# A change to a kernel

A Trainium2 kernel in raw Bass. Each change is traced through the code before it is run; then its result is given, and at the end why.

## The inputs

From the reference program:

~~~python
kernel_name = 'mk_flamingo_gated_d1_seqx_r4_5e74d6'
~~~

The reference program's inputs, by name, type and shape:

~~~text
x: float32 [4, 512, 512]
ctx_2048: float32 [4, 512, 512]
g_xattn: float32 [1]
g_ffn: float32 [1]
L0_xattn_w: float32 [512]
L0_xattn_u: float32 [512]
L0_ffn_ln1_w: float32 [512]
L0_ffn_ln2_w: float32 [512]
L0_ffn_Wq: float32 [512, 512]
L0_ffn_Wk: float32 [512, 512]
L0_ffn_Wv: float32 [512, 512]
L0_ffn_Wo: float32 [512, 512]
L0_ffn_A: float32 [512, 16]
L0_ffn_B: float32 [16, 2048]
L0_ffn_W_in_base: float32 [2048, 512]
L0_ffn_W_up_base: float32 [2048, 512]
L0_ffn_W_down: float32 [512, 2048]
~~~

## The kernel

This version passes the check below. Parts that the changes do not touch are left out, as marked.

~~~python
from contextlib import ExitStack
import numpy as np
import concourse.bass as bass
import concourse.mybir as mybir
F32, F32R, BF16 = mybir.dt.float32, mybir.dt.float32r, mybir.dt.bfloat16
ALU, ACT, AX = mybir.AluOpType, mybir.ActivationFunctionType, mybir.AxisListType
NB, T, D = 4, 512, 512
FF, R, H = 2048, 16, 16
HD = D // H
P = 128
TB, DB = T // P, D // P
NF = FF // P
G = H // 4
VW = 32
GA = H * R + R
LN_EPS, RMS_EPS = 1e-5, 1e-6
MASKED = -1e30
SM_SCALE = float(1.0 / np.sqrt(np.float32(HD)))
# ... lines 19 to 42 stand in the diff
def flamingo_layer(nc, x, ctxT, w4, u4, gates, ln1, ln2, wqT, wkT, wv, wo, a4, b_mod, w_gu, w_down, out):
    es = ExitStack()
    with es:
        top = [nc.sbuf_base + (-nc.sbuf_base) % 64]
        def place(name, shape, dt, at=None):
            size = int(np.prod(shape[1:])) * (2 if dt == BF16 else 4)
            size += -size % 64
            off = top[0] if at is None else at[0]
            if at is None:
                top[0] += size
            else:
                at[0] += size
                assert at[0] <= at[1], name
            return nc.alloc_sbuf_tensor_at(name, shape, dt, offset=off)
        def region(size):
            at = top[0]
            top[0] += size
            return [at, at + size]
        def sem(name):
            return es.enter_context(nc.semaphore(name))
        ident = place("ident", [P, P], F32)
# ... lines 64 to 69 stand in the diff
        gates_sb = place("gates_sb", [P, 2], F32)
        ln1_sb = place("ln1_sb", [P, DB], F32)
        ln2_sb = place("ln2_sb", [P, DB], F32)
        a_sb = place("a_sb", [P, DB, R], F32)
        neg_wp = place("neg_wp", [P, DB], F32)
# ... lines 75 to 81 left out
        minus_half = place("minus_half", [P, TB], F32)
        wq_s = [place(f"wq_{n}", [P, DB, D], F32R) for n in ("hi", "lo")]
        wk_s = [place(f"wk_{n}", [P, DB, D], F32R) for n in ("hi", "lo")]
        ga_s = [place(f"ga_{n}", [P, DB, GA], F32R) for n in ("hi", "lo")]
        b_s = place("b_s", [5 * R, FF], F32R)
        v_aug = place("v_aug", [P, TB, H, VW], F32)
        k_st = [place(f"k_st{i}", [P, 4, T], F32R) for i in range(3)]
        base_at = region(8192)
        raw_b = place("raw_b", [5 * R, FF], F32, list(base_at))
        base = place("base", [P, TB, D], F32, base_at)
        h_at = region(16384)
        first_at = list(h_at)
        h_s = [place(f"h_{n}", [P, DB, T], F32R, h_at) for n in ("hi", "lo")]
        raw_gu = [place(f"raw_gu{i}", [P, 2 * D], F32) for i in range(2)]
        raw_d = [place(f"raw_d{i}", [P, D], F32) for i in range(2)]
# ... lines 97 to 114 left out
        mx = place("mx", [P, TB, 4], F32)
# ... lines 116 to 125 left out
        tcols = place("tcols", [P, TB, 5 * R], F32)
        t_s = place("t_s", [5 * R, T], F32R)
# ... lines 128 to 139 left out
        gu_s = [[place(f"gu{i}_{n}", [P, 2 * D], F32R, r2) for n in ("hi", "lo")] for i in range(2)]
        wd_s = [[place(f"wd{i}_{n}", [P, D], F32R, r2) for n in ("hi", "lo")] for i in range(2)]
        r1 = region(45056)
        r1a = list(r1)
        q_st = [place(f"q_st{i}", [P, 4, T], F32R, r1a) for i in range(3)]
        e_row = [place("e_row0", [P, 4, 1280], F32, r1a), place("e_row1", [P, 4, 1280], F32, e_at)]
        vT = place("vT", [P, DB, T], F32, r1)
        kexp = [place(f"kexp{i}", [P, T], F32, r1 if i < 2 else first_at) for i in range(4)]
        kv = [place(f"kv{i}", [P, T], F32, r1 if i < 2 else first_at) for i in range(4)]
        p_run = place("p_run", [P, T + 1], F32, r1)
        q_run = place("q_run", [P, T + 1], F32, r1)
        yT = place("yT", [P, DB, T], F32, r1)
        r1s = list(r1)
        raw_wo = place("raw_wo", [P, DB, D], F32, r1s)
        woa = place("woa", [P, DB, 4 * R], F32, r1s)
        th = place("th", [P, T], F32, r1)
        gsil = place("gsil", [P, T], F32, r1)
        prod = place("prod", [P, T], F32, r1)
        act_s = [[place(f"act{i}_{n}", [P, T], F32R, r1) for n in ("hi", "lo")] for i in range(2)]
        assert top[0] <= nc.sbuf_usable_end, (top[0], nc.sbuf_usable_end)
        ps = es.enter_context(nc.psum_tensor("ps", [P, 8, 512], F32))
        TPB = 7
        w_ld, woa_ld, b_ld = sem("w_ld"), sem("woa_ld"), sem("b_ld")
        small_ld, x_ld, v_ld = sem("small_ld"), sem("x_ld"), sem("v_ld")
        gu_ld = [sem(f"gu_ld{i}") for i in range(2)]
        d_ld = [sem(f"d_ld{i}") for i in range(2)]
        rep_ld = [sem(f"rep_ld{i}") for i in range(G)]
        nm_ld = [sem(f"nm_ld{i}") for i in range(G)]
        base_free = sem("base_free")
        const_rdy, prep_rdy, pool_own = sem("const_rdy"), sem("prep_rdy"), sem("pool_own")
        decay_rdy, ones_rdy = sem("decay_rdy"), sem("ones_rdy")
        woa_ps, ga_ps, woa_sb, wscaled, wsplit_hi, wsplit_lo, ga_hi, ga_lo = (sem(n) for n in (
            "woa_ps", "ga_ps", "woa_sb", "wscaled", "wsplit_hi", "wsplit_lo", "ga_hi", "ga_lo"))
        stats1, rstd1, xn_rdy, xnT_ps, kt_rdy, kexp_rdy, kv_rdy, recip_rdy, yT_rdy, yT_ps, x1_rdy = (sem(n) for n in (
            "stats1", "rstd1", "xn_rdy", "xnT_ps", "kt_rdy", "kexp_rdy", "kv_rdy", "recip_rdy", "yT_rdy", "yT_ps", "x1_rdy"))
        stats2, rstd2, ms2, rms2, hn_rdy, base_rdy, hnT_ps, hn_hi, hn_lo, h_hi, h_lo = (sem(n) for n in (
# ... lines 176 to 186 stand in the diff
        k_of = lambda cb, first: kexp[cb if first else cb % 2][:]
        kv_of = lambda cb, first: kv[cb if first else cb % 2][:]
        block = es.enter_context(nc.Block())
        @block.sync
        def _(sp):
# ... lines 192 to 197 left out
            def load_d(f):
                sp.dma_start(raw_d[f % 2][:], w_down[blk(f), :]).then_inc(d_ld[f % 2], 16)
# ... lines 200 to 209 left out
            for row in (0, 2 * R, 4 * R):
                sp.dma_start(raw_b[row:row + R, :], b_mod).then_inc(b_ld, 16)
# ... lines 212 to 214 left out
            def batch(b, last):
                def replicate(g):
                    sp.wait_ge(qk_hi, b * 8 * G + 8 * g + 4)
                    sp.dma_start(f32(q_st[g % 3][64:96, :, :]), f32(q_st[g % 3][0:32, :, :])).then_inc(rep_ld[g], 16)
                    sp.wait_ge(qk_hi, b * 8 * G + 8 * g + 8)
                    sp.dma_start(f32(k_st[g % 3][32:64, :, :]), f32(k_st[g % 3][0:32, :, :])).then_inc(rep_ld[g], 16)
                def maxima(g):
                    sp.wait_ge(nmrow_rdy, b * G + g + 1)
                    for c in range(2):
                        sp.dma_start(f32(q_st[g % 3][96 + c:97 + c, :, :]), f32(nmrow[4 * c:4 * c + 4, :])).then_inc(nm_ld[g], 16)
# ... lines 225 to 232 left out
                if not last:
                    sp.wait_ge(pv_ps, (b + 1) * G)
                    load_x(b + 1)
                for f in (2, 3):
                    sp.wait_ge(gu_lo, b * NF + f - 1)
                    load_gu(f)
                sp.wait_ge(wd_lo, b * NF + 1)
# ... lines 240 to 242 left out
                for f in range(NF):
                    if f + 4 < NF + 2 and not (last and f + 4 >= NF):
                        sp.wait_ge(gu_lo, b * NF + f + 3)
                        load_gu((f + 4) % NF)
                    if f + 3 < NF + 2 and not (last and f + 3 >= NF):
                        sp.wait_ge(wd_lo, b * NF + f + 2)
                        load_d((f + 3) % NF)
                for tb in range(TB):
                    sp.wait_ge(fin_rdy, b * TB + tb + 1)
                    sp.dma_start(out[bass.ds(b, 1), blk(tb), :].rearrange("o p d -> (o p) d"), base[:, tb, :]).then_inc(base_free, 16)
# ... lines 253 to 255 left out
            sp.wait_ge(base_free, 64 * (NB + 1))
        @block.gpsimd
        def _(pool):
            pool.memset(b_clear := f32(raw_b[:]), 0.0).then_inc(const_rdy, 1)
            pool.memset(ident[:], 0.0).then_inc(pool_own, 1)
            pool.memset(mask_qk[:], 0.0).then_inc(pool_own, 1)
            pool.memset(mask_kq[:], 0.0).then_inc(pool_own, 1)
            pool.memset(minus_half[:], -0.5).then_inc(const_rdy, 1)
            pool.wait_ge(pool_own, 3)
            pool.affine_select(out=ident[:], in_=ident[:], compare_op=ALU.not_equal, fill=1.0, base=0,
                               pattern=[[-1, P]], channel_multiplier=1).then_inc(pool_own, 1)
            pool.affine_select(out=mask_qk[:], in_=mask_qk[:], compare_op=ALU.is_ge, fill=MASKED, base=0,
                               pattern=[[-1, P]], channel_multiplier=1).then_inc(const_rdy, 1)
            pool.affine_select(out=mask_kq[:], in_=mask_kq[:], compare_op=ALU.is_ge, fill=MASKED, base=0,
                               pattern=[[1, P]], channel_multiplier=-1).then_inc(const_rdy, 1)
            pool.iota(steps[:], [[1, T]], base=0, channel_multiplier=0,
                      allow_small_or_imprecise_dtypes=True).then_inc(const_rdy, 1)
            pool.wait_ge(pool_own, 4)
            pool.tensor_copy(identb[:], ident[:]).then_inc(const_rdy, 1)
            pool.memset(v_aug[:], 0.0).then_inc(pool_own, 1)
            pool.wait_ge(pool_own, 5)
            pool.memset(v_aug[:, :, :, R:R + 1], 1.0).then_inc(const_rdy, 1)
            pool.memset(tcols[:], 0.0).then_inc(const_rdy, 1)
            def rstd_of_x(n):
                pool.wait_ge(stats1, n + 1)
                pool.tensor_tensor(rstd[:], var_eps[:], minus_half[:], ALU.pow).then_inc(rstd1, 1)
            def weigh_values(n, cb, first=False):
# ... lines 283 to 285 left out
                pool.tensor_tensor(kv_of(cb, first), k_of(cb, first), vT[:, cb, :], ALU.mult).then_inc(kv_rdy, 1)
            def product(n, cb, first=False):
                pool.wait_ge(recip_rdy, n * DB + cb + 1)
                pool.tensor_tensor(yT[:, cb, :], kv_of(cb, first), k_of(cb, first), ALU.mult).then_inc(yT_rdy, 1)
            def scales_of_x1(n):
                pool.wait_ge(stats2, n + 1)
                pool.tensor_tensor(rstdb[:], var_epsb[:], minus_half[:], ALU.pow).then_inc(rstd2, 1)
                pool.wait_ge(ms2, n + 1)
                pool.tensor_tensor(rms[:], ms_eps[:], minus_half[:], ALU.pow).then_inc(rms2, 1)
            def low_gu(b, f):
                pool.wait_ge(gu_hi, b * NF + f + 1)
                pool.tensor_tensor(gu_s[f % 2][1][:], raw_gu[f % 2][:], f32(gu_s[f % 2][0][:]), ALU.subtract).then_inc(gu_lo, 1)
# ... lines 298 to 303 stand in the diff
                pool.memset(f32(k_st[i][96:98, :, :]), 1.0).then_inc(ones_rdy, 1)
            pool.wait_ge(ones_rdy, 3)
            for cb in range(DB):
                weigh_values(0, cb, True)
            for cb in range(DB):
# ... lines 309 to 311 left out
                product(0, cb, True)
            scales_of_x1(0)
            pool.wait_ge(wsplit_hi, 2 * DB + 1)
            pool.wait_ge(rms2, 1)
# ... lines 316 to 323 stand in the diff
                        low_gu(b, f + 2)
                    if f + 1 < NF:
                        low_d(b, f + 1)
                    if not last:
# ... lines 328 to 340 left out
        def _(act):
# ... lines 342 to 359 left out
            act.activation(b_s[:], raw_b[:], ACT.Copy).then_inc(wsplit_hi, 1)
            act.wait_ge(ga_ps, 1)
            for db in range(DB):
                act.activation(ga_s[0][:, db, 0:H * R], ps[:, 2 + db // 2, 256 * (db % 2):256 * (db % 2) + 256], ACT.Copy,
                               scale=ln1_sb[:, db:db + 1])
                act.activation(ga_s[0][:, db, H * R:GA], a_sb[:, db, :], ACT.Copy, scale=ln2_sb[:, db:db + 1]).then_inc(ga_hi, 1)
            def normed(n):
# ... lines 367 to 369 left out
                for db in H_ORDER:
                    act.wait_ge(hn_lo, n * DB + db + 1)
                    act.activation(h_s[0][:, db, :], ps[:, HB[db], :], ACT.Copy, scale=ln2_sb[:, db:db + 1]).then_inc(h_hi, 1)
            normed(0)
            def split_gu(b, f):
                act.wait_ge(gu_ld[f % 2], (b * NF + f - f % 2) * 8 + 16)
                if f >= 2:
                    act.wait_ge(up_ps, b * NF + f - 1)
                act.activation(gu_s[f % 2][0][:], raw_gu[f % 2][:], ACT.Copy).then_inc(gu_hi, 1)
# ... lines 379 to 385 stand in the diff
                    act.wait_ge(qk_ps, b * 2 * G + 2 * g + i + 1)
                    if g >= 3 and i == 0:
                        act.wait_ge(st_ps, b * STEPS + 6 * (g - 2))
                    for j in range(4):
                        act.activation((q_st, k_st)[i][g % 3][0:32, j, :], ps[quad(j), 4 + i, :], ACT.Copy).then_inc(qk_hi, 1)
                def values(tb):
                    act.wait_ge(va_ps, b * TB + tb + 1)
                    bank = VALUE_BANK[tb]
                    act.activation(v_aug[:, tb, :, 0:R], ps[:, bank, 0:H * R].rearrange("p (h r) -> p h r", r=R), ACT.Copy)
                    act.activation(h_a[:, tb, :], ps[:, bank, H * R:GA], ACT.Copy).then_inc(va_sb, 1)
                def exps(m):
                    g, s, pr = m // 6, m % 6 // 2, m % 2
                    act.wait_ge(st_ps, b * STEPS + m + 1)
                    if m == 6:
                        act.wait_ge(base_rdy, b + 1)
                    if m % 6 == 0 and g >= 2:
                        act.wait_ge(pv_ps, b * G + g - 1)
                    at, width = ST_E[s]
                    act.activation(e_row[g % 2][:, 2 * pr:2 * pr + 2, at:at + width], ps[:, st_bank(m):st_bank(m) + 2, 0:width],
                                   ACT.Exp, scale=SM_SCALE).then_inc(exp_rdy, 1)
                def weighted(g):
                    act.wait_ge(pv_ps, b * G + g + 1)
                    if g >= 1:
                        act.wait_ge(pvT_ps, b * G + g)
                    act.activation(pvs[:], ps[:, 6, :], ACT.Copy).then_inc(pvs_rdy, 1)
# ... lines 411 to 414 left out
                for n in range(STEPS + LAG):
                    m = n - LAG
                    if m >= 0:
                        exps(m)
                    if n in ROUND_AT:
                        qk_round(*ROUND_AT[n])
                    for tb, at in VALUE_AT.items():
                        if n == at + 1:
                            values(tb)
                    if m >= 6 and m % 6 == 0:
                        weighted(m // 6 - 1)
                    if n in (STEPS - 4, STEPS - 2):
                        split_gu(b, (n - STEPS + 4) // 2)
                weighted(G - 1)
                split_d(b, 0)
                act.wait_ge(modsum_rdy, b + 1)
                act.activation(modt[:], modsum[:], ACT.Tanh).then_inc(modt_rdy, 1)
                for f in range(NF):
                    act.wait_ge(gate_ps, b * NF + f + 1)
# ... lines 434 to 440 stand in the diff
                    if f + 1 < NF:
                        split_d(b, f + 1)
                    if not last and f in KEYS_AT:
                        kexp_step(b + 1, KEYS_AT.index(f))
# ... lines 445 to 450 left out
        def _(dve):
            own = {"base": 0, "n": 0}
            def mine(op):
                own["n"] += 1
                op.then_inc(dve_own, 1)
            def settled():
                dve.wait_ge(dve_own, own["base"] + own["n"])
            dve.wait_ge(small_ld, 80)
            mine(dve.tensor_scalar(neg_wp[:], w_sb[:], 0.0, -1.0, ALU.max, ALU.mult))
            mine(dve.tensor_scalar(w_minus[:], w_sb[:], 0.0, None, ALU.min))
            settled()
            mine(dve.tensor_tensor(bonus[:], u_sb[:], neg_wp[:], ALU.subtract))
            settled()
            mine(dve.tensor_scalar(bonus[:], bonus[:], BONUS_LOW, None, ALU.max))
            settled()
            dve.tensor_scalar(shift[:], bonus[:], 0.0, SHIFT_LOW, ALU.min, ALU.max).then_inc(prep_rdy, 1)
            def moments(stats, mean, var):
                settled()
# ... lines 469 to 477 left out
            def norm1(n, first):
# ... lines 479 to 483 left out
                dve.tensor_scalar(var_eps[:], var[:], LN_EPS, None, ALU.add).then_inc(stats1, 1)
# ... lines 485 to 492 left out
            def keys(n, cb, first, bank=TPB):
                dve.wait_ge(xnT_ps, n * DB + cb + 1)
                if cb == 0 and not first:
                    dve.wait_ge(pv_ps, n * G)
                if cb >= 2 and not first:
                    dve.wait_ge(yT_rdy, n * DB + cb - 1)
                dve.scalar_tensor_tensor(k_of(cb, first), steps[:], neg_wp[:, cb:cb + 1], ps[:, bank, :],
                                         ALU.mult, ALU.add).then_inc(kt_rdy, 1)
# ... lines 501 to 512 left out
            def recips(n, cb, half=None, first=False):
                settled()
                at = slice(0, T) if half is None else slice(half * T // 2, (half + 1) * T // 2)
# ... lines 516 to 520 left out
            def residual1(n, tb, bank=TPB):
                dve.wait_ge(yT_ps, n * TB + tb + 1)
                dve.scalar_tensor_tensor(x_sb[:, tb, :], ps[:, bank, :], gate_t[:, 0:1], x_sb[:, tb, :],
                                         ALU.mult, ALU.add).then_inc(x1_rdy, 1)
                dve.wait_ge(x1_rdy, n * TB + tb + 1)
                mine(dve.bn_stats(bn6b[:, tb, :], x_sb[:, tb, :]))
            def norm2(n):
                moments(bn6b, meanb, varb)
                dve.tensor_scalar(var_epsb[:], varb[:], LN_EPS, None, ALU.add).then_inc(stats2, 1)
# ... lines 530 to 534 left out
                dve.tensor_scalar(ms_eps[:], vr[:], RMS_EPS, None, ALU.add).then_inc(ms2, 1)
# ... lines 536 to 554 left out
            for cb in range(DB):
                scans(0, cb, True)
                recips(0, cb, None, True)
                if cb == 0:
                    mine(dve.memset(woa[:], 0.0))
                    dve.wait_ge(woa_ps, 1)
                    settled()
                    for j in range(4):
                        op = dve.tensor_copy(woa[quad(j), :, R * j:R * j + R], ps[quad(j), 0, 0:DB * R].rearrange("p (t r) -> p t r", r=R))
                    op.then_inc(woa_sb, 1)
            dve.wait_ge(ga_hi, DB)
            for db in range(DB):
                dve.scalar_tensor_tensor(ga_s[1][:, db, 0:H * R], ps[:, 2 + db // 2, 256 * (db % 2):256 * (db % 2) + 256],
                                         ln1_sb[:, db:db + 1], f32(ga_s[0][:, db, 0:H * R]), ALU.mult, ALU.subtract)
                dve.scalar_tensor_tensor(ga_s[1][:, db, H * R:GA], a_sb[:, db, :], ln2_sb[:, db:db + 1],
                                         f32(ga_s[0][:, db, H * R:GA]), ALU.mult, ALU.subtract).then_inc(ga_lo, 1)
# ... lines 571 to 574 left out
            def normed(n):
                for db in range(DB):
                    dve.wait_ge(hn_hi, n * DB + db + 1)
                    dve.tensor_tensor(hn_s[1][:, db, :], ps[:, HB[db], :], f32(hn_s[0][:, db, :]), ALU.subtract).then_inc(hn_lo, 1)
                for i, db in enumerate(H_ORDER):
                    dve.wait_ge(h_hi, n * DB + i + 1)
# ... lines 581 to 588 stand in the diff
            def make_base(b):
                dve.wait_ge(base_free, 64 * (b + 1))
                for tb in range(TB):
                    op = dve.tensor_scalar(base[:, tb, :], x_sb[:, tb, :], base_mul[:, tb:tb + 1], base_add[:, tb:tb + 1],
                                           ALU.mult, ALU.add)
                op.then_inc(base_rdy, 1)
            def batch(b, last):
                own["base"], own["n"] = own_prologue + b * DVE_OWN_PER_BATCH, 0
                def qk_low(g, i, heads=range(4)):
                    st, at = ((q_st, 32), (k_st, 64))[i]
                    for j in heads:
                        dve.wait_ge(qk_hi, b * 8 * G + 8 * g + 4 * i + j + 1)
                        op = dve.tensor_tensor(st[g % 3][at:at + 32, j, :], ps[quad(j), 4 + i, :], f32(st[g % 3][0:32, j, :]), ALU.subtract)
                    if 3 in heads:
# ... lines 603 to 616 stand in the diff
                def minus_max_rows(g):
                    dve.wait_ge(nm_ps, b * G + g + 1)
                    if g >= 1:
                        dve.wait_ge(nm_ld[g - 1], 32 * (b + 1))
                    dve.tensor_copy(nmrow[:], ps[0:8, TPB, :]).then_inc(nmrow_rdy, 1)
                def weighted(g):
                    dve.wait_ge(pvT_ps, b * G + g + 1)
                    pvT = ps[:, TPB, :].rearrange("p (q j c) -> p q j c", q=TB, j=4)
                    mine(dve.reciprocal(rl[:], pvT[:, :, :, R]))
                    settled()
                    for qb in range(TB):
                        op = dve.tensor_tensor(pvn[:, qb, :, :], pvT[:, qb, :, 0:R], rl[:, qb, :].unsqueeze(2).broadcast_to([P, 4, R]), ALU.mult)
                    op.then_inc(pvT_used, 1)
                    dve.wait_ge(pvT_used, b * G + g + 1)
                    mine(dve.reduce_sum(modp[:, g, :, :], pvn[:].rearrange("p q j r -> p q r j"), AX.X))
                qk_low(0, 0)
                qk_low(0, 1)
                for n in range(STEPS + LAG):
                    if n < STEPS:
                        maxima(n)
                    if n % 6 == 5 and n < STEPS:
# ... lines 638 to 650 stand in the diff
                dve.wait_ge(modt_rdy, b + 1)
                mine(dve.scalar_tensor_tensor(t_mod[:], modt[:], MOD_SCALE, h_a[:], ALU.mult, ALU.mult))
                settled()
                dve.tensor_copy(tcols[:, :, 0:R].bitcast(F32R), t_mod[:])
                mine(dve.tensor_copy(tcols[:, :, 4 * R:5 * R].bitcast(F32R), t_mod[:]))
                settled()
                dve.tensor_tensor(tcols[:, :, 2 * R:3 * R], t_mod[:], tcols[:, :, 0:R], ALU.subtract).then_inc(t_rdy, 1)
                dve.wait_ge(tT_ps, b + 1)
                dve.tensor_copy(t_s[:], ps[0:5 * R, TPB, :]).then_inc(tT_rdy, 1)
                for f in range(NF):
# ... lines 661 to 669 stand in the diff
                    dve.wait_ge(act_hi, b * NF + f + 1)
                    dve.tensor_tensor(act_s[f % 2][1][:], prod[:], f32(act_s[f % 2][0][:]), ALU.subtract).then_inc(act_lo, 1)
                    if not last:
                        n = b + 1
                        if f == 0:
# ... lines 675 to 702 left out
        def _(pe):
            def split_matmul(dst, w_hi, w_lo, m_hi, m_lo, start, stop):
                pe.matmul(dst, w_hi, m_hi, start=start, stop=False)
                pe.matmul(dst, w_hi, m_lo, start=False, stop=False)
                return pe.matmul(dst, w_lo, m_hi, start=False, stop=stop)
# ... lines 708 to 736 left out
            for db in range(DB):
                for jt in range(DB):
                    at = 256 * (db % 2) + 4 * R * jt
# ... lines 740 to 748 left out
            def batch(b, last):
                def project(g, i, dbs=range(DB)):
# ... lines 751 to 753 left out
                    elif 0 in dbs:
                        pe.wait_ge(qk_lo, b * 2 * G + 2 * (g - 1) + i + 1)
                    for db in dbs:
                        op = split_matmul(ps[:, 4 + i, :], w[0][:, db, blk(g)], w[1][:, db, blk(g)], hn_s[0][:, db, :], hn_s[1][:, db, :],
                                          db == 0, db == DB - 1)
                    if DB - 1 in dbs:
                        op.then_inc(qk_ps, 1)
                def values(tb):
# ... lines 762 to 765 left out
                    for db in range(DB):
                        op = split_matmul(ps[:, VALUE_BANK[tb], 0:GA], hn_s[0][:, db, blk(tb)], hn_s[1][:, db, blk(tb)],
                                          ga_s[0][:, db, :], ga_s[1][:, db, :], db == 0, db == DB - 1)
                    op.then_inc(va_ps, 1)
                def scores(n):
                    g, s, pr = n // 6, n % 6 // 2, n % 2
# ... lines 772 to 800 stand in the diff
                    if g == 0:
                        pe.wait_ge(va_sb, b * TB + 3)
                    else:
                        pe.wait_ge(nmrow_rdy, b * G + g)
                    if g >= 2:
                        pe.wait_ge(pvT_used, b * G + g - 1)
                    for qb in range(TB):
                        op = pe.transpose(ps[0:8, TPB, blk(qb)], nmc[:, qb, :], ident[:])
# ... lines 809 to 814 stand in the diff
                        pe.wait_ge(pvs_rdy, b * G + g)
                    for kb in range(TB):
                        w = T - kb * P
                        for j in range(4):
                            op = pe.matmul(ps[quad(j), 6, kb * P:T], v_aug[:, kb, 4 * g + j, :], e_row[g % 2][:, j, E_AT[kb]:E_AT[kb] + w],
                                           start=kb == 0, stop=kb == TB - 1)
                    op.then_inc(pv_ps, 1)
                def weighed_T(g):
                    pe.wait_ge(pvs_rdy, b * G + g + 1)
                    pe.wait_ge(nmrow_rdy, b * G + min(g + 2, G))
                    if g == G - 1:
                        pe.wait_ge(pvT_used, b * G + g)
# ... lines 827 to 832 stand in the diff
                pe.wait_ge(ga_lo, DB)
                values(0)
                values(1)
                for n in range(min(PROJ_AT.values()), STEPS + LAG):
                    if 0 <= n < STEPS:
                        scores(n)
                    if n % 6 == 0 and 6 <= n <= STEPS:
                        maxima_T(n // 6 - 1)
                    for g, at in PROJ_AT.items():
                        if at <= n < at + 4:
                            project(g, (n - at) // 2, ((0, 1), (2, 3))[(n - at) % 2])
                    for tb, at in VALUE_AT.items():
# ... lines 845 to 900 stand in the diff
                        rows_y(b + 1, f - Y_AT)
                    if not last and f == NF - 1:
                        pe.wait_ge(prod_rdy, b * NF + f)
                        for db in (0, 1):
                            normed_T(b + 1, db)
                    if f >= 1:
                        down(f - 1)
                if not last:
                    pe.wait_ge(prod_rdy, (b + 1) * NF)
                    for db in (2, 3):
                        normed_T(b + 1, db)
                down(NF - 1)
# ... lines 913 to 915 left out
def kernel(x, ctx_2048, g_xattn, g_ffn, L0_xattn_w, L0_xattn_u, L0_ffn_ln1_w, L0_ffn_ln2_w, L0_ffn_Wq, L0_ffn_Wk,
# ... lines 917 to 920 left out
    col = lambda v: np.ascontiguousarray(a(v).reshape(DB, P).T)
    tiles = lambda m: a(m).reshape(NF, P, DB, P).transpose(0, 3, 2, 1)
    w_gu = np.ascontiguousarray(np.stack([tiles(L0_ffn_W_in_base), tiles(L0_ffn_W_up_base)], axis=2).reshape(NF, P, 2 * D))
# ... lines 924 to 939 left out
~~~

## The check

Each version is built for the chip and then run in the instruction-level simulator with its race detector on. The run must end, and the outputs must be finite and agree with the reference within bounds. A version can fail by a data race, a semaphore race, a deadlock, NaN or inf, wrong values, a read of memory that it has not written, or a refusal by the build. The simulator fills memory that was never written with NaN and refuses most reads of bytes that still belong to an earlier tile.

## Change 1, to the kernel above

~~~diff
--- before.py
+++ after.py
@@ -19,24 +19,24 @@
 MOD_SCALE = 0.1
 BONUS_LOW, SHIFT_LOW = -70.0, -40.0
 DGE_SCRATCH = 1024
-DVE_OWN_PER_BATCH = 62
+DVE_OWN_PER_BATCH = 46
 E_AT = [0, 640, 1024, 512]
 S_STEPS = [[(0, 3)], [(P, 2), (0, 0)], [(0, 1)]]
 ST_STEPS = [[(0, 0)], [(P, 1), (0, 3)], [(0, 2)]]
 ST_E = [(0, 512), (512, 512), (1024, 256)]
 STEPS = 6 * G
-LAG = 9
-PROJ_AT = {1: -2, 2: 4, 3: 11}
-ROUND_AT = {0: (1, 0), 2: (1, 1), 6: (2, 0), 8: (2, 1), 14: (3, 0), 15: (3, 1)}
-LOW_AT = {0: [(1, 0, 0)], 1: [(1, 0, 2)], 2: [(1, 1, 0)], 3: [(1, 1, 2)],
-          6: [(2, 0, 0)], 7: [(2, 0, 2)], 8: [(2, 1, 0)], 9: [(2, 1, 2)],
-          15: [(3, 0, 0)], 16: [(3, 0, 2), (3, 1, 0)], 17: [(3, 1, 2)]}
+LAG = 8
+PROJ_AT = {1: -2, 2: 3, 3: 10}
+ROUND_AT = {0: (1, 0), 2: (1, 1), 5: (2, 0), 7: (2, 1), 13: (3, 0), 14: (3, 1)}
+LOW_AT = {0: [(1, 0, 0)], 1: [(1, 0, 2)], 2: [(1, 1, 0)], 3: [(1, 1, 2)], 5: [(2, 0, 0)], 6: [(2, 0, 2)], 7: [(2, 1, 0)], 8: [(2, 1, 2)], 14: [(3, 0, 0)], 15: [(3, 0, 2), (3, 1, 0)], 16: [(3, 1, 2)]}
+NORM_LAG = LAG + 8
 BASE_AT = 4
 TWO_PAIRS = 17
 VALUE_BANK = [6, 7, 7, 6]
 VALUE_AT = {2: 2, 3: 3}
 HB = [6, 7, 4, 5]
 H_ORDER = [2, 3, 0, 1]
+PE_MASKS_FROM = 18
 st_bank = lambda m: 0 if m >= TWO_PAIRS and m % 2 else 2
 KEYS_AT, SCANS_AT, RECIP_AT = [2, 3, 5, 6], [3, 4, 6, 7], [(3, 4), (5, 5), (6, 7), (8, 8)]
 Y_AT, NORM2_AT = 9, 13
@@ -64,6 +64,7 @@
         identb = place("identb", [P, P], BF16)
         mask_qk = place("mask_qk", [P, P], BF16)
         mask_kq = place("mask_kq", [P, P], BF16)
+        tick = place("tick", [P, TB], F32)
         steps = place("steps", [P, T], F32)
         w_sb = place("w_sb", [P, DB], F32)
         u_sb = place("u_sb", [P, DB], F32)
@@ -176,11 +177,11 @@
             "stats2", "rstd2", "ms2", "rms2", "hn_rdy", "base_rdy", "hnT_ps", "hn_hi", "hn_lo", "h_hi", "h_lo"))
         qk_ps, qk_hi, qk_lo, va_ps, va_sb, s_ps, smax_rdy, nmc_rdy, nm_ps, nmrow_rdy = (sem(n) for n in (
             "qk_ps", "qk_hi", "qk_lo", "va_ps", "va_sb", "s_ps", "smax_rdy", "nmc_rdy", "nm_ps", "nmrow_rdy"))
-        st_ps, exp_rdy, pv_ps, pvs_rdy, pvT_ps, pvT_used, modsum_rdy, modt_rdy, t_rdy, tT_ps, tT_rdy = (sem(n) for n in (
-            "st_ps", "exp_rdy", "pv_ps", "pvs_rdy", "pvT_ps", "pvT_used", "modsum_rdy", "modt_rdy", "t_rdy", "tT_ps", "tT_rdy"))
-        gu_hi, gu_lo, wd_hi, wd_lo, gate_ps, up_ps, down_ps, th_rdy, prod_rdy, act_hi, act_lo, fin_rdy = (sem(n) for n in (
-            "gu_hi", "gu_lo", "wd_hi", "wd_lo", "gate_ps", "up_ps", "down_ps", "th_rdy", "prod_rdy", "act_hi", "act_lo", "fin_rdy"))
-        dve_own = sem("dve_own")
+        st_ps, exp_rdy, masked_rdy, pv_ps, pvs_rdy, pvT_ps, pvT_used, modsum_rdy, modt_rdy, t_rdy, tT_ps, tT_rdy = (sem(n) for n in (
+            "st_ps", "exp_rdy", "masked_rdy", "pv_ps", "pvs_rdy", "pvT_ps", "pvT_used", "modsum_rdy", "modt_rdy", "t_rdy", "tT_ps", "tT_rdy"))
+        gu_hi, gu_lo, wd_hi, wd_lo, gate_ps, up_ps, down_ps, th_rdy, gsil_rdy, prod_rdy, act_hi, act_lo, mlp_ps, fin_rdy = (sem(n) for n in (
+            "gu_hi", "gu_lo", "wd_hi", "wd_lo", "gate_ps", "up_ps", "down_ps", "th_rdy", "gsil_rdy", "prod_rdy", "act_hi", "act_lo", "mlp_ps", "fin_rdy"))
+        dve_own, tick_rdy = sem("dve_own"), sem("tick_rdy")
         f32 = lambda ap: ap.bitcast(F32)
         blk = lambda i: slice(i * P, (i + 1) * P)
         quad = lambda j: slice(32 * j, 32 * j + 32)
@@ -298,6 +299,14 @@
             def low_d(b, f):
                 pool.wait_ge(wd_hi, b * NF + f + 1)
                 pool.tensor_tensor(wd_s[f % 2][1][:], raw_d[f % 2][:], f32(wd_s[f % 2][0][:]), ALU.subtract).then_inc(wd_lo, 1)
+            def causal(b, m):
+                g, s, pr = m // 6, m % 6 // 2, m % 2
+                at, n = ST_E[s][0], len(ST_STEPS[s])
+                pool.wait_ge(exp_rdy, b * STEPS + m + 1)
+                pool.tensor_tensor(tick[:], minus_half[:], minus_half[:], ALU.add).then_inc(tick_rdy, 1)
+                diag = e_row[g % 2][:, 2 * pr:2 * pr + 2, at:at + n * P].rearrange("p h (k c) -> p h k c", c=P)
+                pool.affine_select(out=diag, in_=diag, compare_op=ALU.is_ge, fill=0.0, base=0,
+                                   pattern=[[0, 2], [0, n], [1, P]], channel_multiplier=-1).then_inc(masked_rdy, 1)
             rstd_of_x(0)
             pool.wait_ge(rstd1, 1)
             for i in range(3):
@@ -316,8 +325,11 @@
             pool.tensor_tensor(b_s[4 * R:5 * R, :], raw_b[4 * R:5 * R, :], f32(b_s[4 * R:5 * R, :]), ALU.subtract).then_inc(base_free, 64)
             pool.wait_ge(base_free, 64)
             def batch(b, last):
-                low_gu(b, 0)
-                low_gu(b, 1)
+                for m in range(STEPS):
+                    if m < PE_MASKS_FROM:
+                        causal(b, m)
+                    if m + LAG in (STEPS - 3, STEPS - 1):
+                        low_gu(b, (m + LAG - STEPS + 3) // 2)
                 low_d(b, 0)
                 for f in range(NF):
                     if f + 2 < NF:
@@ -379,7 +391,7 @@
             def split_d(b, f):
                 act.wait_ge(d_ld[f % 2], (b * NF + f - f % 2) * 8 + 16)
                 if f >= 2:
-                    act.wait_ge(down_ps, b * NF + f - 1)
+                    act.wait_ge(down_ps, b * (NF - 1) + f - 1)
                 act.activation(wd_s[f % 2][0][:], raw_d[f % 2][:], ACT.Copy).then_inc(wd_hi, 1)
             def batch(b, last):
                 def qk_round(g, i):
@@ -434,7 +446,7 @@
                     act.activation(th[:], ps[:, 4 + (2 * f) % 3, :], ACT.Tanh, scale=0.5).then_inc(th_rdy, 1)
                     act.wait_ge(prod_rdy, b * NF + f + 1)
                     if f >= 2:
-                        act.wait_ge(down_ps, b * NF + f - 1)
+                        act.wait_ge(down_ps, b * (NF - 1) + f - 1)
                     act.activation(act_s[f % 2][0][:], prod[:], ACT.Copy).then_inc(act_hi, 1)
                     if f + 2 < NF:
                         split_gu(b, f + 2)
@@ -581,8 +593,8 @@
                     dve.scalar_tensor_tensor(h_s[1][:, db, :], ps[:, HB[db], :], ln2_sb[:, db:db + 1], f32(h_s[0][:, db, :]),
                                              ALU.mult, ALU.subtract).then_inc(h_lo, 1)
             def finish(b):
-                dve.wait_ge(down_ps, (b + 1) * NF)
                 for tb in range(TB):
+                    dve.wait_ge(mlp_ps, b * TB + tb + 1)
                     dve.scalar_tensor_tensor(base[:, tb, :], ps[:, tb, :], half_gate[:], base[:, tb, :],
                                              ALU.mult, ALU.add).then_inc(fin_rdy, 1)
             normed(0)
@@ -603,14 +615,18 @@
                         op.then_inc(qk_lo, 1)
                 def maxima(n):
                     g, s, pr = n // 6, n % 6 // 2, n % 2
-                    dve.wait_ge(s_ps, b * STEPS + n + 1)
                     if n % 6 == 0 and g >= 1:
                         dve.wait_ge(nmc_rdy, b * G + g)
-                    for at, qb in S_STEPS[s]:
-                        op = dve.reduce_max(mx[:, qb, 2 * pr:2 * pr + 2], ps[:, 0:2, at:at + (qb + 1) * P], AX.X)
-                    op.then_inc(smax_rdy, 1)
+                    for i in range(2):
+                        j = 2 * pr + i
+                        dve.wait_ge(s_ps, 2 * (b * STEPS + n) + i + 1)
+                        for at, qb in S_STEPS[s]:
+                            op = dve.reduce_max(mx[:, qb, j:j + 1], ps[:, i, at:at + (qb + 1) * P], AX.X)
+                        op.then_inc(smax_rdy, 1)
+                        for lg, li, j0 in LOW_AT.get(n, ()):
+                            qk_low(lg, li, (j0 + i,))
                 def minus_max(g):
-                    dve.wait_ge(smax_rdy, b * STEPS + 6 * g + 6)
+                    dve.wait_ge(smax_rdy, 2 * (b * STEPS + 6 * g + 6))
                     mine(dve.tensor_scalar(nmc[:, :, 0:4].bitcast(F32R), mx[:], -1.0, None, ALU.mult))
                     settled()
                     dve.scalar_tensor_tensor(nmc[:, :, 4:8], mx[:], -1.0, nmc[:, :, 0:4], ALU.mult, ALU.subtract).then_inc(nmc_rdy, 1)
@@ -638,13 +654,10 @@
                         minus_max(n // 6)
                     if n % 6 == 0 and 6 <= n <= STEPS:
                         minus_max_rows(n // 6 - 1)
-                    for g, i, j in LOW_AT.get(n, ()):
-                        qk_low(g, i, (j, j + 1))
                     if n == BASE_AT:
                         make_base(b)
-                    m = n - LAG
-                    if m >= 7 and m % 6 == 1:
-                        weighted(m // 6 - 1)
+                    if n >= NORM_LAG and (n - NORM_LAG) % 6 == 0:
+                        weighted((n - NORM_LAG) // 6)
                 weighted(G - 1)
                 settled()
                 dve.reduce_sum(modsum[:], modp[:].rearrange("p g q r -> p q r g"), AX.X).then_inc(modsum_rdy, 1)
@@ -661,9 +674,9 @@
                     dve.wait_ge(th_rdy, b * NF + f + 1)
                     if f >= 1:
                         dve.wait_ge(prod_rdy, b * NF + f)
-                    mine(dve.scalar_tensor_tensor(gsil[:], th[:], 1.0, ps[:, 4 + (2 * f) % 3, :], ALU.add, ALU.mult))
+                    dve.scalar_tensor_tensor(gsil[:], th[:], 1.0, ps[:, 4 + (2 * f) % 3, :], ALU.add, ALU.mult).then_inc(gsil_rdy, 1)
                     dve.wait_ge(up_ps, b * NF + f + 1)
-                    settled()
+                    dve.wait_ge(gsil_rdy, b * NF + f + 1)
                     if f >= 1:
                         dve.wait_ge(act_lo, b * NF + f)
                     dve.tensor_tensor(prod[:], gsil[:], ps[:, 4 + (2 * f + 1) % 3, :], ALU.mult).then_inc(prod_rdy, 1)
@@ -772,29 +785,31 @@
                     if n % 6 == 0:
                         pe.wait_ge(rep_ld[g], 32 * (b + 1))
                         pe.wait_ge(qk_lo, b * 2 * G + 2 * g + 2)
-                    if n >= 1:
-                        pe.wait_ge(smax_rdy, b * STEPS + n)
                     for i in range(2):
                         j = 2 * pr + i
+                        if n >= 1:
+                            pe.wait_ge(smax_rdy, 2 * (b * STEPS + n) + i - 1)
                         for at, qb in S_STEPS[s]:
                             w = (qb + 1) * P
                             pe.matmul(ps[:, i, at:at + w], q_st[g % 3][0:96, j, blk(qb)], k_st[g % 3][0:96, j, 0:w], start=True, stop=False)
                             op = pe.matmul(ps[:, i, at + w - P:at + w], identb[:], mask_qk[:], start=False, stop=True)
-                    op.then_inc(s_ps, 1)
+                        op.then_inc(s_ps, 1)
                 def scores_T(m):
                     g, s, pr = m // 6, m % 6 // 2, m % 2
                     if m % 6 == 0:
                         pe.wait_ge(nm_ld[g], 32 * (b + 1))
                     if m == TWO_PAIRS:
-                        pe.wait_ge(smax_rdy, (b + 1) * STEPS)
+                        pe.wait_ge(smax_rdy, 2 * (b + 1) * STEPS)
                     elif m >= 1:
                         pe.wait_ge(exp_rdy, b * STEPS + (m if m < TWO_PAIRS else m - 1))
                     for i in range(2):
                         j = 2 * pr + i
                         for at, kb in ST_STEPS[s]:
                             w = T - kb * P
-                            pe.matmul(ps[:, st_bank(m) + i, at:at + w], k_st[g % 3][0:98, j, blk(kb)], q_st[g % 3][0:98, j, kb * P:T], start=True, stop=False)
-                            op = pe.matmul(ps[:, st_bank(m) + i, at:at + P], identb[:], mask_kq[:], start=False, stop=True)
+                            op = pe.matmul(ps[:, st_bank(m) + i, at:at + w], k_st[g % 3][0:98, j, blk(kb)], q_st[g % 3][0:98, j, kb * P:T],
+                                           start=True, stop=m < PE_MASKS_FROM)
+                            if m >= PE_MASKS_FROM:
+                                op = pe.matmul(ps[:, st_bank(m) + i, at:at + P], identb[:], mask_kq[:], start=False, stop=True)
                     op.then_inc(st_ps, 1)
                 def maxima_T(g):
                     pe.wait_ge(nmc_rdy, b * G + g + 1)
@@ -809,6 +824,7 @@
                     op.then_inc(nm_ps, 1)
                 def weigh(g):
                     pe.wait_ge(exp_rdy, b * STEPS + 6 * g + 6)
+                    pe.wait_ge(masked_rdy, b * PE_MASKS_FROM + min(6 * g + 6, PE_MASKS_FROM))
                     if g == 0:
                         pe.wait_ge(va_sb, (b + 1) * TB)
                     else:
@@ -827,6 +843,40 @@
                     for qb in range(TB):
                         op = pe.transpose(ps[:, TPB, blk(qb)], pvs[:, blk(qb)], ident[:])
                     op.then_inc(pvT_ps, 1)
+                def gate(f, dbs=range(DB)):
+                    if 0 in dbs:
+                        if f == 0:
+                            pe.wait_ge(qk_lo, (b + 1) * 2 * G)
+                        elif f >= 2:
+                            pe.wait_ge(prod_rdy, b * NF + f - 1)
+                        pe.wait_ge(gu_lo, b * NF + f + 1)
+                    for db in dbs:
+                        split_matmul(ps[:, 4 + (2 * f) % 3, :], gu_s[f % 2][0][:, blk(db)], gu_s[f % 2][1][:, blk(db)],
+                                     h_s[0][:, db, :], h_s[1][:, db, :], db == 0, False)
+                def gate_mod(f):
+                    if f == 0:
+                        pe.wait_ge(base_free, 64)
+                        pe.wait_ge(tT_rdy, b + 1)
+                    pe.matmul(ps[:, 4 + (2 * f) % 3, :], b_s[:, blk(f)], t_s[:], start=False, stop=True).then_inc(gate_ps, 1)
+                def up(f, dbs=range(DB)):
+                    if f >= 1:
+                        pe.wait_ge(gsil_rdy, b * NF + f)
+                    for db in dbs:
+                        op = split_matmul(ps[:, 4 + (2 * f + 1) % 3, :], gu_s[f % 2][0][:, D + db * P:D + (db + 1) * P],
+                                          gu_s[f % 2][1][:, D + db * P:D + (db + 1) * P],
+                                          h_s[0][:, db, :], h_s[1][:, db, :], db == 0, db == DB - 1)
+                    if DB - 1 in dbs:
+                        op.then_inc(up_ps, 1)
+                def down(f):
+                    pe.wait_ge(act_lo, b * NF + f + 1)
+                    pe.wait_ge(wd_lo, b * NF + f + 1)
+                    for tb in range(TB):
+                        op = split_matmul(ps[:, tb, :], act_s[f % 2][0][:, blk(tb)], act_s[f % 2][1][:, blk(tb)],
+                                          wd_s[f % 2][0][:], wd_s[f % 2][1][:], f == 0, f == NF - 1)
+                        if f == NF - 1:
+                            op.then_inc(mlp_ps, 1)
+                    if f < NF - 1:
+                        op.then_inc(down_ps, 1)
                 pe.wait_ge(hn_lo, (b + 1) * DB)
                 project(0, 0)
                 project(0, 1)
@@ -845,56 +895,34 @@
                         if n == at:
                             values(tb)
                     m = n - LAG
+                    if m == STEPS - 6:
+                        gate(0)
                     if m >= 0:
                         scores_T(m)
                     if m >= 6 and m % 6 == 0:
                         weigh(m // 6 - 1)
                     if m >= 7 and m % 6 == 1:
                         weighed_T(m // 6 - 1)
-                def gate(f):
-                    if f == 0:
-                        pe.wait_ge(qk_lo, (b + 1) * 2 * G)
-                    elif f >= 2:
-                        pe.wait_ge(prod_rdy, b * NF + f - 1)
-                    pe.wait_ge(gu_lo, b * NF + f + 1)
-                    for db in range(DB):
-                        split_matmul(ps[:, 4 + (2 * f) % 3, :], gu_s[f % 2][0][:, blk(db)], gu_s[f % 2][1][:, blk(db)],
-                                     h_s[0][:, db, :], h_s[1][:, db, :], db == 0, False)
-                def gate_mod(f):
-                    if f == 0:
-                        pe.wait_ge(base_free, 64)
-                        pe.wait_ge(tT_rdy, b + 1)
-                    pe.matmul(ps[:, 4 + (2 * f) % 3, :], b_s[:, blk(f)], t_s[:], start=False, stop=True).then_inc(gate_ps, 1)
-                def up(f):
+                    if m in (STEPS - 4, STEPS - 2):
+                        up(0, ((m - STEPS + 4) // 2,))
+                up(0, (2,))
+                weigh(G - 1)
+                weighed_T(G - 1)
+                gate(1, (0, 1, 2))
+                pe.wait_ge(t_rdy, b + 1)
+                for tb in range(TB):
+                    op = pe.transpose(ps[0:5 * R, TPB, blk(tb)], tcols[:, tb, :], ident[:])
+                op.then_inc(tT_ps, 1)
+                up(0, (3,))
+                gate_mod(0)
+                gate(1, (3,))
+                gate_mod(1)
+                for f in range(NF):
+                    if f >= 2:
+                        gate(f)
+                        gate_mod(f)
                     if f >= 1:
-                        pe.wait_ge(prod_rdy, b * NF + f)
-                    for db in range(DB):
-                        op = split_matmul(ps[:, 4 + (2 * f + 1) % 3, :], gu_s[f % 2][0][:, D + db * P:D + (db + 1) * P],
-                                          gu_s[f % 2][1][:, D + db * P:D + (db + 1) * P],
-                                          h_s[0][:, db, :], h_s[1][:, db, :], db == 0, db == DB - 1)
-                    op.then_inc(up_ps, 1)
-                def down(f):
-                    pe.wait_ge(act_lo, b * NF + f + 1)
-                    pe.wait_ge(wd_lo, b * NF + f + 1)
-                    for tb in range(TB):
-                        op = split_matmul(ps[:, tb, :], act_s[f % 2][0][:, blk(tb)], act_s[f % 2][1][:, blk(tb)],
-                                          wd_s[f % 2][0][:], wd_s[f % 2][1][:], f == 0, f == NF - 1)
-                    op.then_inc(down_ps, 1)
-                weigh(G - 1)
-                for f in range(NF):
-                    gate(f)
-                    if f > 0:
-                        gate_mod(f)
-                    else:
-                        weighed_T(G - 1)
-                    up(f)
-                    if f == 0:
-                        pe.wait_ge(t_rdy, b + 1)
-                        pe.wait_ge(pvT_used, (b + 1) * G)
-                        for tb in range(TB):
-                            op = pe.transpose(ps[0:5 * R, TPB, blk(tb)], tcols[:, tb, :], ident[:])
-                        op.then_inc(tT_ps, 1)
-                        gate_mod(0)
+                        up(f)
                     if not last and f in KEYS_AT:
                         keys_T(b + 1, KEYS_AT.index(f))
                     if not last and Y_AT <= f < Y_AT + TB:
~~~

### Trace

1. The hunks, in order.
- Constants: `DVE_OWN_PER_BATCH` 62 to 46, `LAG` 9 to 8, `PROJ_AT`, `ROUND_AT` and `LOW_AT` shifted, `NORM_LAG` = 16, `PE_MASKS_FROM` = 18.
- New SBUF buffer `tick` (16 bytes, padded to 64). New semaphores `masked_rdy`, `gsil_rdy`, `mlp_ps`, `tick_rdy`.
- Pool: `causal` on `e_row`, with `low_gu` moved into a 24-trip loop.
- ACT: two `down_ps` waits rescaled.
- DVE: `finish` waits `mlp_ps`; `maxima` works per head with `qk_low` inside; `weighted` is rescheduled; `gsil` gets its own semaphore.
- PE: `s_ps` per head, `smax_rdy` doubled, diagonal mask only for m >= 18, extra wait in `weigh`, and `gate`/`up`/`down` moved up and interleaved (banks 4, 5, 6 and 0 to 3).

2. Own count. The only `mine` removed is on `gsil`, 16 per batch: 62 - 16 = 46. `gsil_rdy` reaches b*16+f+1 before `prod` reads `gsil`, and it replaces the `settled()`. The constant agrees.

3. Score counts. Step n, bank i posts `s_ps` = 2(24b+n)+i+1, which is what `maxima` awaits. PE overwrites bank i at `smax_rdy` >= 2(24b+n)+i-1. For n=1, i=0 that is 1, the first reduction of step 0; for n=1, i=1 it is 2; for n=23, i=1 it is 46, the reduction of step 22, bank 1. Full count 48 guards m=17, which takes banks 0 and 1. `minus_max(0)` awaits 12, six steps of two. All match.

4. Low parts. `qk_low(lg, li, (j0 + i,))` covers heads j0 and j0+1. At n=15: heads (3,0,2), (3,1,0), then (3,0,3), (3,1,1); at n=16, (3,1,2) and (3,1,3). Head 3 alone increments `qk_lo`, giving 8 per batch. Group 3 is needed by scores(18); group 2 ends at n=8, before 12; group 1 ends at n=3, before 6.

5. Can the tighter schedule close a cycle? project(2,0) at n=3 needs `qk_lo` 3, from maxima(1); project(2,1) at n=5 needs 4, from maxima(3). project(3,0) at n=10 and project(3,1) at n=12 need 5 and 6, from n=6 and n=8. maxima(14) needs round (3,0), which is ACT n=13 and needs `st_ps` 6 from PE n=13. maxima(15) needs round (3,1), ACT n=14, placed after exps(6). That needs scores_T(6) at PE n=14, which needs `nm_ld[1]`, from DVE n=12. No arrow points forward. The SP order of `replicate` and `maxima` is left out; relative to `exps`, rounds (2,1) and (3,1) keep their places (7 before 8 as 8 before 9; 14 with 14 as 15 with 15), so the dependency shape is unchanged there.

6. Bank 7. DVE `weighted` runs at n=16, 22, 28 for groups 0, 1, 2 and once after the loop for 3. weighed_T(0), (1), (2) run at PE n=15, 21, 27. maxima_T(2) at n=18 needs `pvT_used` 1, given at DVE n=16; maxima_T(3) at n=24 needs 2, given at n=22. weighed_T(2) needs `nmrow_rdy` 4, given at DVE n=24. The chain advances.

7. The wait `pvT_used, (b + 1) * G` before the `tcols` transposes is gone. Does bank 7 still get read then? PE waits `t_rdy`; DVE issues that after `modt_rdy`, which follows `modsum_rdy`, which follows its own `pvT_used` wait inside weighted(3). That closes the removed wait transitively.

8. Pool mask. `causal` waits exp_rdy 24b+m+1. For s=1 the score columns hold kb=3 at 0..128 and kb=1 at 128..512, so `e_row` 512..768 is two diagonal blocks; n=2 covers both. s=0 masks 0..128 and s=2 masks 1024..1152. The predicate c - p >= 0 is that of `mask_kq`. The unmasked exponent is overwritten by 0.0 before use; overflow would need a raw excess near 500 over the row maximum, which the printed normalisation makes implausible, though the inputs are not shown.

9. `weigh(g)` waits `masked_rdy` 18b + min(6g+6, 18): 6, 12, 18, 18. Group 3 is masked on PE in m=18..23, so skipping Pool is right. Reuse of `e_row[0]` at m=12 waits `pv_ps`, behind weigh(0), behind its masks. The slots are ordered.

10. Offsets in `r1`: `q_st` takes 24576 bytes and `e_row[0]` 24576..45056; `th`, `gsil`, `prod` and `act_s` start at 28800 and overlap `e_row[0]`. Does early `gate(0)` expose this? `th` waits `gate_ps`, posted by `gate_mod(0)` after weigh(2) and weigh(3). No overlap in time.

11. Early MLP. gate(0) at m=18 writes bank 4 after `qk_lo` 8(b+1), which covers readers of banks 4 and 5. It needs `gu_lo` 1: Pool does it after causal(13), ACT splits at n=20 after exps(12). Pool m=15 handles f=1, after the split at n=22. Up slices at m=20, 22, then 2, then 3 post `up_ps` once. gate(1) uses bank 6 after weighed_T(3) awaited `pvs_rdy`, so the last copy has read it.

12. Rotation: up(1) writes bank 4 after `gsil_rdy` 1; gate(2) bank 5 after `prod_rdy` 1; up(2) bank 6 after `gsil_rdy` 2; gate(3) bank 4 after `prod_rdy` 2; up(15) bank 5 after `gsil_rdy` 15, whose gate(14) was in bank 5. Each wait names the true last reader. down(0) to banks 0..3 follows weigh(3), which awaited all exps.

13. `down_ps` now counts 15 per batch. f=2 waits 15b+1 (down 0), f=15 waits 15b+14 (down 13). For f=0 and 1 of the next batch, ACT is behind later PE results; the Trainium skill says matmuls complete in program order. `mlp_ps` posts four per batch, and `finish` reads bank tb while PE writes a later bank. Any further `down_ps` user in left-out lines is unseen.

14. `tick` is written by every `causal` with no wait on `tick_rdy`. Is that a race? Only Pool touches it, with the same partitions, and nothing reads it. The Trainium skill says the cores are unsynchronised with each other but each starts its share of the next instruction after finishing its own; both writes of a partition come from one core. The values are equal as well. How strictly the detector treats this write after write is not shown; it stays a residual risk.

15. Operands: `affine_select` and `tensor_tensor` on Pool touch SBUF only, `affine_select` with one partition and three free dims. The space growth is 64 bytes; the total cannot be formed.

16. Weighing: no certain fault was found. The riskiest new access is Pool rewriting `e_row` between ACT and PE, closed by `pe.wait_ge(masked_rdy, b * PE_MASKS_FROM + min(6 * g + 6, PE_MASKS_FROM))`. The weaker doubt is `tick`. The forecast is a pass.

Verdict before the run: it passes the check (chance of passing: 77 in 100).

### Result

The version produced NaN or inf.

~~~text
NonfiniteError: dt.float32@ps_set+1024:[[4096, 128], [1, 1024]]_acted has 1073 nonfinite elements, 0.818634033203125%
~~~

## Trying a fix

The message names `ps` from element 1024, 1024 elements on 128 partitions: banks 2 and 3, what `exps` reads at width 512. `_acted` points to the `ACT.Exp` result; 1073 of 131072 elements are nonfinite. `maxima` takes row maxima under `mask_qk`, so future keys are unbounded by them. The changed `scores_T` omits `mask_kq` for m < `PE_MASKS_FROM`, 18. A future score about 500 above the maximum then overflows after `SM_SCALE`, before `causal` can zero it. The diagonal must be masked before the exponential. Pool cannot read PSUM, and unmasked maxima could underflow every causal weight. Setting `PE_MASKS_FROM` to 0 masks both blocks of s=1 and the single blocks of s=0 and s=2 on TensorE, keeping the new schedule.

~~~diff
--- before.py
+++ after.py
@@ -37,5 +37,5 @@
 HB = [6, 7, 4, 5]
 H_ORDER = [2, 3, 0, 1]
-PE_MASKS_FROM = 18
+PE_MASKS_FROM = 0
 st_bank = lambda m: 0 if m >= TWO_PAIRS and m % 2 else 2
 KEYS_AT, SCANS_AT, RECIP_AT = [2, 3, 5, 6], [3, 4, 6, 7], [(3, 4), (5, 5), (6, 7), (8, 8)]
~~~

Every exponential again sees -1e30 on forbidden entries. `causal` is never called, `weigh` waits for `masked_rdy` 0, and its wait on `exp_rdy` orders ACT before TensorE. `low_gu` still waits for `gu_hi`, so removing the Pool masks opens no overwrite. No count or space grows, and `tick` goes unused. The early `gate` and `up` work, `down_ps` and `mlp_ps` could still hide a second fault through left-out lines, but the printed counts agree, so a pass is likely. Chance of passing: 87 in 100.

The patched version passed the check.

The run confirms that masking every step before `ACT.Exp` removes the nonfinite results; the patched version was not run on a chip. The patch cures the overflow. It gives up the part of the change that moved masks for m below 18 from TensorE to Pool, and leaves `causal`, `tick` and `tick_rdy` unused. The new counts and the early `gate` and `up` passed within this one run.

## Why change 1 failed

The rule is that an exponential is sure to stay finite only where the subtracted maximum covers its input, or where that input is masked or otherwise bounded first. Before the change, the `identb[:], mask_kq[:]` matmul in `scores_T` ran for each m and added `MASKED` before ACT read the bank, so the forbidden entries came out as 0.

By the code, `affine_select` fills by index and `weigh` waits for `masked_rdy`, so on a chip the inf would likely be replaced before use. The check objects to the inf in the activation's own result.

The trace in hindsight. Step 8 went wrong. It reached the exact place and the right threshold, "a raw excess near 500 over the row maximum", and then called it implausible because of "the printed normalisation". It did not ask which keys that maximum covers. For the first query of the first block it is that query's single allowed score, while 127 other keys in the diagonal block go unmasked through `ACT.Exp`. Nothing printed bounds those differences.

Step 16 then ranked the ordering of `e_row` and the write to `tick` as the risks and omitted the overflow. The doubt about `tick` in step 14 did not show in the result; the patched version never writes `tick`, so its run does not settle that doubt. The counts in steps 2 to 7 and 10 to 13 agree with the printed code, and the patched version keeps that reordering. The ordering of the Pool masks in step 9 is no longer exercised, since `masked_rdy` is now awaited at 0.

To carry over. When a change moves a causal mask from before an exponential to after it, check that the subtracted maximum also covers the entries that are no longer masked. If it covers only the allowed keys, exp can overflow before the fill is applied.
